# A change to a kernel

A Trainium2 kernel in raw Bass. Each change is traced through the code before it is run; then its result is given, and at the end why.

## The inputs

From the reference program:

~~~python
kernel_name = 'mk_seq_postln_d1_jaxref_r4_c0add1'
_drawn_inputs = setup_inputs
def setup_inputs(seed: int=0):
    np.random.seed(seed)
    _w = jnp.asarray
    def _L0_attn_setup():
        import jax, jax.numpy as jnp
        import numpy as np
        HIDDEN = 256
        STATE = 16
        BATCH = 4
        SEQ = 1024
        LN_EPS = 1e-05
        key = jax.random.key(seed)
        k_x, k_a, k_b, k_c, k_d = jax.random.split(key, 5)
        x = jax.random.normal(k_x, (BATCH, SEQ, HIDDEN), dtype=jnp.float32)
        A = jax.random.normal(k_a, (STATE, STATE), dtype=jnp.float32) * 0.1
        B = jax.random.normal(k_b, (STATE, HIDDEN), dtype=jnp.float32) * 0.1
        C = jax.random.normal(k_c, (HIDDEN, STATE), dtype=jnp.float32) * 0.1
        D = jax.random.normal(k_d, (HIDDEN, HIDDEN), dtype=jnp.float32) * 0.1
        gamma = jnp.ones((HIDDEN,), dtype=jnp.float32)
        beta = jnp.zeros((HIDDEN,), dtype=jnp.float32)
        return {'x': x, 'A': A, 'B': B, 'C': C, 'D': D, 'gamma': gamma, 'beta': beta}
    _L0_attn_in = _L0_attn_setup()
    def _L0_ffn_setup():
        import jax, jax.numpy as jnp
        import numpy as np
        BLOCK = 16
        _GRID = jnp.array([0.0, 0.5, 1.0, 1.5, 2.0, 3.0, 4.0, 6.0], dtype=jnp.float32)
        _MID = jnp.array([0.25, 0.75, 1.25, 1.75, 2.5, 3.5, 5.0], dtype=jnp.float32)
        def fp4_quant_dequant(x):
            shape = x.shape
            xb = x.reshape(shape[:-1] + (shape[-1] // BLOCK, BLOCK))
            scale = jnp.max(jnp.abs(xb), axis=-1, keepdims=True) / 6.0
            scale = jnp.maximum(scale, jnp.float32(1e-12))
            xn = xb / scale
            idx = jnp.searchsorted(_MID, jnp.abs(xn))
            q = _GRID[idx] * jnp.sign(xn) * scale
            return q.reshape(shape)
        def fp4_linear(x, w):
            xq = fp4_quant_dequant(x)
            wq = fp4_quant_dequant(w)
            return jnp.einsum('bsk,nk->bsn', xq, wq)
        key = jax.random.key(seed)
        k1, k2, k3, k4 = jax.random.split(key, 4)
        H, I = (256, 704)
        x = jax.random.normal(k1, (4, 1024, H), dtype=jnp.float32)
        w_gate = jax.random.normal(k2, (I, H), dtype=jnp.float32) * 0.02
        w_up = jax.random.normal(k3, (I, H), dtype=jnp.float32) * 0.02
        w_down = jax.random.normal(k4, (H, I), dtype=jnp.float32) * 0.02
        return {'x': x, 'w_gate': w_gate, 'w_up': w_up, 'w_down': w_down}
    _L0_ffn_in = _L0_ffn_setup()
    _d = {'L0_attn_x': _L0_attn_in['x'], 'L0_attn_A': _L0_attn_in['A'], 'L0_attn_B': _L0_attn_in['B'], 'L0_attn_C': _L0_attn_in['C'], 'L0_attn_D': _L0_attn_in['D'], 'L0_attn_gamma': _L0_attn_in['gamma'], 'L0_attn_beta': _L0_attn_in['beta'], 'L0_ffn_w_gate': _L0_ffn_in['w_gate'], 'L0_ffn_w_up': _L0_ffn_in['w_up'], 'L0_ffn_w_down': _L0_ffn_in['w_down']}
    _x0 = _d['L0_attn_x']
    _d['L0_attn_x'] = jax.random.normal(jax.random.fold_in(jax.random.key(seed), 1), (4, 2048, 256), dtype=_x0.dtype)
    del _x0
    return _d
def setup_inputs(seed=0):
    import zlib
    import numpy as np
    out = dict(_drawn_inputs(seed))
    spreads = {'L0_attn_gamma': (1.0, 0.2), 'L0_attn_beta': (0.0, 0.1)}
    factors = {}
    for name, (base, spread) in spreads.items():
        noise = np.random.default_rng([zlib.crc32(name.encode()), seed]).standard_normal(out[name].shape)
        drawn = base * np.exp(spread * noise) if base else spread * noise
        out[name] = jnp.asarray(drawn.astype(out[name].dtype))
    for name, factor in factors.items():
        out[name] = (out[name] * factor).astype(out[name].dtype)
    return out
~~~

## The kernel

This version passes the check below. Parts that the changes do not touch are left out, as marked.

~~~python
from contextlib import ExitStack
import concourse.bass as bass
from concourse import mybir
F32 = mybir.dt.float32
F32R = mybir.dt.float32r
ALU = mybir.AluOpType
ACT = mybir.ActivationFunctionType
AX_X = mybir.AxisListType.X
P = 128
CHUNK = 8
SUPER = 8
BLOCK = 16
# ... lines 13 to 18 left out
def ssm_fp4_ffn(nc, x, A, B, C, D, gamma, beta, w_gate, w_up, w_down, out):
# ... lines 20 to 42 left out
    NKD = len(KD)
# ... lines 44 to 49 left out
    W_GROUPS = [(0, "gu", 0, 2), (1, "gu", 2, 2), (1, "gu", 4, 2), (2, "gu", 6, 2), (2, "gu", 8, 1),
                (3, "gu", 9, 2), (4, "dA", 0, 0), (4, "dB", 0, 0), (5, "dA", 1, 0), (5, "dB", 1, 0)]
# ... lines 52 to 58 left out
    with ExitStack() as ctx:
        def sb(name, shape, dt=F32):
            return ctx.enter_context(nc.sbuf_tensor(name, shape, dt))
        def bank(name):
            return ctx.enter_context(nc.psum_tensor(name, [P, 512], F32))
        def sem(name):
            return ctx.enter_context(nc.semaphore(name))
        ident = sb("ident", [P, P])
        neg_half = sb("neg_half", [P, 1])
        eps = sb("eps", [P, 1])
        unread = sb("unread", [P, 1])
# ... lines 70 to 84 left out
        bRaw = sb("bRaw", [N, H])
        csum = sb("csum", [P, 4])
        power = sb("power", [N, 2 * SQUARES, N])
        qRev = sb("qRev", [N, CHUNK + 1, N])
        gPair = sb("gPair", [P, KH, 3 * N])
        tMat = sb("tMat", [P, P])
        sRev = sb("sRev", [N, 2 * SUPER, N])
        fLast = sb("fLast", [N, CHUNKS])
        carry = sb("carry", [N, BATCH, SPB + 1])
        enter = sb("enter", [P, SUPERS])
        FREE = 2 * W_COLS
        scratch = sb("scratch", [P, FREE + 17 * H])
        wX = scratch[:, 0:W_COLS]
        wM = scratch[:, W_COLS:2 * W_COLS]
        wAm = sb("wAm", [P, 3, W_COLS // BLOCK])
        wTwice = sb("wTwice", [P, KH, P])
        def view(at, width, copies):
            assert at + width <= FREE + 17 * H
            part = scratch[:, at:at + width]
            return part if copies == 1 else part.rearrange("p (b k) -> p b k", b=copies)
        DOWN = WG_ROWS * H
        x1 = view(0, CHUNK * H, CHUNK)
        hAm = view(CHUNK * H, 4 * FB, 4)
        hSc = view(CHUNK * H + 4 * FB, 4 * FB, 4)
        hRc = view(CHUNK * H + 8 * FB, 4 * FB, 4)
        outTile = view(DOWN, RING * H, RING)
        hTail = view(DOWN + RING * H, 2 * P, 2)
        silu = view(W_COLS, 2 * FF, 2)
        hx = view(W_COLS + 2 * FF, 2 * FF, 2)
        hq = view(W_COLS + DOWN, 2 * FF, 2)
        xTile = view(FREE, RING * H, RING)
        xb = view(FREE + 4 * H, RING * H, RING)
        x1p = view(FREE + 8 * H, RING * H, RING)
        xq = view(FREE + 12 * H, 2 * H, 2)
        xm = view(FREE + 14 * H, 2 * H, 2)
        junk = view(FREE + 16 * H, H, 1)
        assert CHUNK * H + 12 * FB <= DOWN and 4 * FF <= DOWN
        xtHi = sb("xtHi", [P, 2, KH, P], F32R)
        xtLo = sb("xtLo", [P, 2, KH, P], F32R)
        htHi = sb("htHi", [P, 2, NKD, P], F32R)
        htLo = sb("htLo", [P, 2, NKD, P], F32R)
        xtTile = sb("xtTile", [P, RING, KH, P])
        stTile = sb("stTile", [P, RING, P], F32R)
        tHi = sb("tHi", [P, 2, KH, P], F32R)
        tLo = sb("tLo", [P, 2, KH, P], F32R)
        qPad = htHi[:, :, 0:SUPER // 2, :].bitcast(F32)
        cHi = xtHi[0:N, 0, :, :].rearrange("p c k -> p (c k)")
        cLo = xtLo[0:N, 0, :, :].rearrange("p c k -> p (c k)")
        nr2t = sb("nr2t", [P, CHUNK]); nr3t = sb("nr3t", [P, CHUNK])
        ms1 = sb("ms1", [P, CHUNK]); ve1t = sb("ve1t", [P, CHUNK]); rs1 = sb("rs1", [P, CHUNK])
        sum2 = sb("sum2", [P, CHUNK]); nm2t = sb("nm2t", [P, CHUNK]); ss2 = sb("ss2", [P, CHUNK])
        ve2t = sb("ve2t", [P, CHUNK]); rs2 = sb("rs2", [P, CHUNK])
        sum3 = sb("sum3", [P, CHUNK]); nm3t = sb("nm3t", [P, CHUNK]); ss3 = sb("ss3", [P, CHUNK])
        ve3t = sb("ve3t", [P, CHUNK]); rs3 = sb("rs3", [P, CHUNK])
        xAm = sb("xAm", [P, 4, HB]); xSc = sb("xSc", [P, 4, HB]); xRc = sb("xRc", [P, 4, HB])
        gu = ctx.enter_context(nc.psum_tensor("gu", [P, 3 * 512], F32))
        yb = bank("yb")
        turned = ctx.enter_context(nc.psum_tensor("turned", [P, 2 * 512], F32))
        grid = ctx.enter_context(nc.psum_tensor("grid", [P, 2 * 512], F32))
        GU_CUTS = [(0, 512), (512, 1024), (1024, GU)]
        amH = gu[:, GU:GU + FB]
        xt = turned[:, 0:H]
        ht = turned[:, H:H + NKD * P]
        db = turned[:, 512:512 + H]
        hm = grid[:, 0:FF]
        pwBank = gu[:, 0:512]
        gBank = [gu[:, 512:1024], grid[:, 0:512]]
        xtBank = [[yb[:, 0:512], gu[:, 1024:1536]], [grid[:, 0:512], gu[:, 1024:1536]]]
        dBank = turned[:, 512:1024]
        cBank = turned[:, 0:512]
        wbanks = [turned[:, 0:512], grid[:, 512:1024]]
        fBank = [gu[:, 512:1024], turned[:, 512:1024]]
        chainBank = [gu[:, 0:512], grid[:, 0:512]]
# ... lines 158 to 164 stand in the diff
        s_sums = sem("s_sums"); s_sumc = sem("s_sumc"); s_local = sem("s_local"); s_tDiag = sem("s_tDiag"); s_tMat = sem("s_tMat"); s_dc = sem("s_dc"); s_last = sem("s_last"); s_wzero = sem("s_wzero"); s_wtwice = sem("s_wtwice")
        s_link = [sem("s_link0"), sem("s_link1")]; s_linkc = [sem("s_linkc0"), sem("s_linkc1")]
        s_st_ps = sem("s_st_ps"); s_sthi = sem("s_sthi"); s_states = sem("s_states")
        s_wmax = sem("s_wmax"); s_wsum = sem("s_wsum"); s_wam = sem("s_wam"); s_wxn = sem("s_wxn"); s_wm = sem("s_wm"); s_wg = sem("s_wg")
        s_wq = sem("s_wq"); s_wt = sem("s_wt"); s_whi = sem("s_whi"); s_wlo = sem("s_wlo")
        s_ld = [sem(f"s_ld{r}") for r in range(RING)]
        s_ldt = [sem(f"s_ldt{r}") for r in range(RING)]
        s_ldx = [sem(f"s_ldx{r}") for r in range(RING)]
        s_st = [sem(f"s_st{r}") for r in range(RING)]
        s_thi = sem("s_thi"); s_tlo = sem("s_tlo")
        s_y = sem("s_y"); s_sq1 = sem("s_sq1"); s_ve1 = sem("s_ve1"); s_pow1 = sem("s_pow1")
        s_nr2 = sem("s_nr2"); s_nr3 = sem("s_nr3")
        s_u = sem("s_u"); s_xb = sem("s_xb"); s_x1p = sem("s_x1p")
        s_nm2 = sem("s_nm2"); s_sq2 = sem("s_sq2"); s_ve2 = sem("s_ve2"); s_pow2 = sem("s_pow2")
        s_x1 = sem("s_x1"); s_amx = sem("s_amx"); s_xnx = sem("s_xnx"); s_mx = sem("s_mx")
        s_gx = sem("s_gx"); s_qx = sem("s_qx"); s_tx = sem("s_tx"); s_xhi = sem("s_xhi"); s_xlo = sem("s_xlo")
        s_gate = sem("s_gate"); s_up = sem("s_up"); s_silu = sem("s_silu"); s_h = sem("s_h")
        s_hi = sem("s_hi"); s_lo = sem("s_lo"); s_t = sem("s_t")
        s_amh = sem("s_amh"); s_xnh = sem("s_xnh"); s_mh = sem("s_mh"); s_gh = sem("s_gh"); s_qh = sem("s_qh")
        s_dn = sem("s_dn")
        s_r = sem("s_r"); s_nm3 = sem("s_nm3"); s_sq3 = sem("s_sq3"); s_ve3 = sem("s_ve3")
        s_pow3 = sem("s_pow3"); s_out = sem("s_out")
        s_xam = sem("s_xam"); s_xsc = sem("s_xsc"); s_xsum = sem("s_xsum")
        s_ham = sem("s_ham"); s_hsc = sem("s_hsc"); s_hsum = sem("s_hsum")
        s_dve = sem("s_dve")
        dve_own = [0]
        x_v = x.rearrange("b (h p t) d -> (b h) p t d", p=P, t=CHUNK)
        out_v = out.rearrange("b (h p t) d -> (b h) p t d", p=P, t=CHUNK)
        def blocks(ap):
            return ap.rearrange("p (b k) -> p b k", k=BLOCK)
        def each_block(ap, n):
            return ap.unsqueeze(2).to_broadcast([P, n, BLOCK])
        PEELED = 2
        def copied(eng, u):
            eng.wait_ge(s_xtc, sum(k not in VECTOR_COPIES for k in range(u + 1)))
            if min(VECTOR_COPIES) <= u:
                eng.wait_ge(s_xtcv, sum(k in VECTOR_COPIES for k in range(u + 1)))
        def run(eng, ops, first):
            last = max(lag for _, lag in ops)
            def step(h, i, inside):
                for op, lag in ops:
                    if inside or 0 <= CHUNK * h + i - lag < TILES:
                        op(h, i - lag)
            for h in range(PEELED):
                for i in range(CHUNK):
                    if CHUNK * h + i >= first:
                        step(h, i, False)
            with eng.Fori(PEELED, HALVES) as h:
                for i in range(CHUNK):
                    step(h, i, True)
            for i in range(last):
                step(HALVES, i, False)
        def done(h, m):
            return h * CHUNK + (m + 1)
        def done_dma(h, m):
            return h * (16 * CHUNK // RING) + 16 * (m // RING + 1)
        def w_target(g, low):
            _, what, k, n = W_GROUPS[g]
            src = wbanks[g % 2]
            if what == "gu":
                dst = (wguLo if low else wguHi)[:, :, k * P:(k + n) * P].rearrange("p c (r k) -> p r c k", k=P)
                return dst, src[:, 0:n * KH * P].rearrange("p (r c k) -> p r c k", r=n, c=KH)
            first = 0 if what == "dA" else KDA
            return ((wdLo if low else wdHi)[:, first:first + KDA, k * P:(k + 1) * P],
                    src[:, 0:KDA * P].rearrange("p (c k) -> p c k", k=P))
        TAIL = 5
        def is_late(h, m):
            return isinstance(h, int) and h * CHUNK + m >= TILES - TAIL
        HALF = KDA * P
        SPLIT = 1
        def is_last(h, m):
            return isinstance(h, int) and h * CHUNK + m >= TILES - SPLIT
        def part(h, m, k):
# ... lines 238 to 254 left out
        def as_f32(ap):
            return ap.bitcast(F32)
# ... lines 257 to 264 left out
        def _(sp):
# ... lines 266 to 297 left out
            sp.wait_ge(s_pad, 1)
            for q, part_ in enumerate((cHi, cLo, cHi)):
                sp.dma_start(as_f32(cStack[N * q:N * q + N, :]), as_f32(part_)).then_inc(s_cstack, 16)
            load_x(4)
            load_x(5)
            sp.wait_ge(s_qpad0, 1)
            for c in range(SUPER):
                r = SUPER - 1 - c
                sp.dma_start(qPad[N * r:N * r + N, c // 4, c % 4, :],
                             qRev[:, 0:CHUNK, :].rearrange("p a n -> p (a n)")).then_inc(s_qpad, 16)
# ... lines 308 to 319 left out
            def load_states(h, m):
# ... lines 321 to 328 left out
                for q, part_ in enumerate((statesHi, statesHi, statesLo)):
                    if isinstance(tile, int) and tile == 0 and q % 2 == 0:
                        sp.wait_ge(s_states if q else s_sthi, 1)
                    sp.dma_start(as_f32(stTile[N * q:N * q + N, r, :]), as_f32(part_[rows, cols])).then_inc(s_ld[r], 16)
# ... lines 333 to 356 left out
        def _(pool):
            nc.gpsimd.memset(neg_half[:, :], -0.5).then_inc(s_half, 1)
            nc.gpsimd.memset(ident[:, :], 0.0).then_inc(s_const, 1)
# ... lines 360 to 363 left out
            pool.wait_ge(s_const, 1)
            nc.gpsimd.affine_select(out=ident[:, :], in_=ident[:, :], compare_op=ALU.not_equal, fill=1.0,
                                    base=0, pattern=[[-1, P]], channel_multiplier=1).then_inc(s_const, 1)
            pool.wait_ge(s_const, 2)
            nc.gpsimd.tensor_copy(tMat[:, :], ident[:, :]).then_inc(s_tDiag, 1)
            nc.gpsimd.memset(qPad, 0.0).then_inc(s_qpad0, 1)
            nc.gpsimd.memset(as_f32(cStack[:, :]), 0.0)
            nc.gpsimd.memset(as_f32(stTile[:, :, :]), 0.0).then_inc(s_pad, 1)
# ... lines 372 to 389 left out
            def w_twice():
                pool.wait_ge(s_wlo, len(W_GROUPS))
                nc.gpsimd.tensor_copy(wdHi[REST:P, NKD - 1, :], as_f32(wdLo[REST:P, NKD - 1, :])).then_inc(s_wzero, 1)
                nc.gpsimd.tensor_copy(wdLo[0:REST, NKD - 1, :], as_f32(wdHi[0:REST, NKD - 1, :])).then_inc(s_wzero, 1)
                pool.wait_ge(s_wzero, 2)
                nc.gpsimd.memset(as_f32(wdLo[REST:P, NKD - 1, :]), 0.0).then_inc(s_wzero, 1)
# ... lines 396 to 410 left out
            def t_lo(h, m):
                pool.wait_ge(s_thi, done(h, m))
                nc.gpsimd.tensor_tensor(tLo[:, m % 2, :, :], tile_columns(h, m), as_f32(tHi[:, m % 2, :, :]),
# ... lines 414 to 511 left out
        def _(act):
# ... lines 513 to 531 left out
            act.wait_ge(s_half, 1)
            nc.scalar.activation(unread[:, :], neg_half[:, :], ACT.Silu)
            act.wait_ge(s_const, 2)
            def pw_init():
                act.wait_ge(s_small, 32)
                nc.scalar.copy(power[:, 0, :], aRaw[:, :]).then_inc(s_pwc, 1)
                nc.scalar.copy(qRev[:, CHUNK, :], ident[0:N, 0:N]).then_inc(s_pwc, 1)
                nc.scalar.copy(sRev[:, SUPER, :], ident[0:N, 0:N]).then_inc(s_pwc, 1)
# ... lines 540 to 550 left out
            def sums_copy(p):
                act.wait_ge(s_sums, BPP * (p + 1))
                nc.scalar.copy(as_f32(statesHi[:, p * 512:(p + 1) * 512]), fBank[p][:, :]).then_inc(s_sumc, 1)
# ... lines 554 to 598 left out
            def silu_gate(h, m):
                act.wait_ge(s_gate, done(h, m))
                nc.scalar.activation(silu[:, m % 2, :], gu[:, 0:FF], ACT.Silu).then_inc(s_silu, 1)
# ... lines 602 to 711 left out
            xt_copy(29)
            xt_copy(30)
            nm2(0, 0)
            xt_copy(31)
            sq2(0, 0)
            mean_square(0, 1)
            ve2(0, 0)
            ve1(0, 1)
            t_hi(0, 3)
            nr2(0, 0)
            norm2(0, 0)
            sums_copy(1)
            w_hi(8)
            nm2(0, 1)
            sq2(0, 1)
            last_states(1)
            x_abs(0, 0)
            ve2(0, 1)
            mean_square(0, 2)
            w_hi(9)
            ve1(0, 2)
            nr2(0, 1)
            t_hi(0, 4)
            norm2(0, 1)
            x_hi(0, 0)
            nm2(0, 2)
            sq2(0, 2)
            ve2(0, 2)
            mean_square(0, 3)
            x_abs(0, 1)
            t_hi(0, 5)
            ve1(0, 3)
            nr2(0, 2)
            norm2(0, 2)
            silu_gate(0, 0)
            nm2(0, 3)
            x_hi(0, 1)
            sq2(0, 3)
            x_abs(0, 2)
            ve2(0, 3)
            mean_square(0, 4)
            t_hi(0, 6)
            ve1(0, 4)
            nr2(0, 3)
            norm2(0, 3)
            silu_gate(0, 1)
            nm2(0, 4)
            x_hi(0, 2)
            sq2(0, 4)
            x_abs(0, 3)
            ve2(0, 4)
            nr2(0, 4)
            norm2(0, 4)
            h_abs(0, 0)
            mean_square(0, 5)
            t_hi(0, 7)
            ve1(0, 5)
            states_hi(1)
            h_abs(0, 1)
            silu_gate(0, 2)
            nm2(0, 5)
            x_abs(0, 4)
            h_hi(0, 0)
            mean_square(0, 6)
            sq2(0, 5)
            ve1(0, 6)
            ve2(0, 5)
            x_hi(0, 3)
            run(act, [(norm3, 11), (nm3, 9), (sq3, 9), (nr2, 3), (norm2, 3), (t_hi, 0), (h_hi, 7), (h_abs, 6),
                      (silu_gate, 5), (nm2, 2), (x_hi, 4), (sq2, 2), (nr3, 10), (ve2, 2), (mean_square, 1),
                      (x_abs, 3), (ve1, 1), (ve3, 9)], FILLED["act"])
        @block.vector
        def _(dve):
            def own(ins):
# ... lines 786 to 791 stand in the diff
                own(nc.vector.tensor_reduce(csum[:, 0:KH], dBank.rearrange("p (c k) -> p c k", c=KH), AX_X, ALU.add))
                own(nc.vector.tensor_scalar(csum[:, KH:2 * KH], csum[:, 0:KH], -1.0 / H, None, ALU.mult))
                for c in range(KH):
                    bias = csum[:, KH + c:KH + c + 1]
                    own(nc.vector.tensor_scalar(dHi[:, c, :], dBank[:, c * H:(c + 1) * H], bias, None, ALU.add))
                    ins = nc.vector.scalar_tensor_tensor(out=dLo[:, c, :], in0=dBank[:, c * H:(c + 1) * H], scalar=bias,
                                                         in1=as_f32(dHi[:, c, :]), op0=ALU.add, op1=ALU.subtract)
                ins.then_inc(s_dDone, 1)
                dve.wait_ge(s_dT, 2)
                own(nc.vector.tensor_reduce(csum[0:N, 0:1], cBank[0:N, 0:H], AX_X, ALU.add))
                own(nc.vector.tensor_scalar(csum[0:N, 1:2], csum[0:N, 0:1], -1.0 / H, None, ALU.mult))
                own(nc.vector.tensor_scalar(cHi, cBank[0:N, 0:H], csum[0:N, 1:2], None, ALU.add))
                nc.vector.scalar_tensor_tensor(out=cLo, in0=cBank[0:N, 0:H], scalar=csum[0:N, 1:2], in1=as_f32(cHi),
                                               op0=ALU.add, op1=ALU.subtract).then_inc(s_dDone, 1)
            def xt_copy(u):
                dve.wait_ge(s_xt, u + 1)
                nc.vector.tensor_copy(x_columns(u), xtBank[u // 16][u % 2]).then_inc(s_xtcv, 1)
            def w_max(k):
                at, n = W_PIECES[k]
                b0, nb = at // BLOCK, n // BLOCK
                for q, (first, count) in enumerate(((0, 1), (1, 3), (2, 1), (4, 1))):
                    if k == first:
                        dve.wait_ge(s_wload[q], 16 * count)
                nc.vector.tensor_reduce(wAm[:, 0, b0:b0 + nb], blocks(wX[:, at:at + n]), AX_X, ALU.max,
                                        apply_absolute_value=True).then_inc(s_wmax, 1)
            def w_recip(k):
                at, n = W_PIECES[k]
                b0, nb = at // BLOCK, n // BLOCK
                am, sc, up_ = (wAm[:, q, b0:b0 + nb] for q in range(3))
                dve.wait_ge(s_wmax, k + 1)
                nc.vector.tensor_scalar(sc, am, SIXTH, MIN_SCALE, ALU.mult, ALU.max)
                own(nc.vector.tensor_scalar(up_, am, SIXTH_UP, MIN_SCALE, ALU.mult, ALU.max))
                nc.vector.reciprocal(am, up_).then_inc(s_wam, 1)
            def w_sum(k):
                at, n = W_PIECES[k]
                wx, wm = wX[:, at:at + n], wM[:, at:at + n]
                dve.wait_ge(s_wm, k + 1)
                nc.vector.scalar_tensor_tensor(out=wx, in0=wm, scalar=LEAST, in1=wx, op0=ALU.max,
                                               op1=ALU.add).then_inc(s_wsum, 1)
            def w_grid(k):
                at, n = W_PIECES[k]
                wx, wm = wX[:, at:at + n], wM[:, at:at + n]
                dve.wait_ge(s_wsum, k + 1)
                nc.vector.scalar_tensor_tensor(out=wm, in0=wm, scalar=LEAST, in1=wx, op0=ALU.max,
                                               op1=ALU.subtract, reverse1=True).then_inc(s_wg, 1)
            def w_lo(g):
                dve.wait_ge(s_whi, g + 1)
                hi, _ = w_target(g, 0)
                dst, src = w_target(g, 1)
                nc.vector.tensor_tensor(dst, src, as_f32(hi), ALU.subtract).then_inc(s_wlo, 1)
            def link(p, k):
                bank_ = chainBank[p]
                ent = enter[:, p * SPP:(p + 1) * SPP]
                mine = carry[:, p * BPP:(p + 1) * BPP, :]
                dve.wait_ge(s_link[p], k + 1)
                if k == 0:
                    ins = nc.vector.tensor_copy(ent, bank_[:, 0:SPP])
                elif k == 1:
                    dve.wait_ge(s_last, p + 1)
                    ins = nc.vector.tensor_tensor(mine[:, :, 1:], by_batch(bank_[0:N, 0:SPP]),
                                                  last_chunks(p, SUPER - 1), ALU.add)
                elif k < ROUNDS + 2:
                    d = 2 ** (k - 2)
                    ins = nc.vector.tensor_tensor(mine[:, :, 1 + d:], mine[:, :, 1 + d:],
                                                  by_batch(bank_[0:N, 0:SPP])[:, :, 0:SPB - d], ALU.add)
                else:
                    ins = nc.vector.tensor_tensor(ent, ent, bank_[:, 0:SPP], ALU.add)
                ins.then_inc(s_linkc[p], 1)
            def states_lo(p):
                dve.wait_ge(s_sthi, p + 1)
                cols = slice(p * 512, (p + 1) * 512)
                nc.vector.tensor_tensor(statesLo[:, cols], fBank[p][:, :], as_f32(statesHi[:, cols]),
                                        ALU.subtract).then_inc(s_states, 1)
            def scale_gamma(h, m):
# ... lines 866 to 899 left out
            def x_lo(h, m):
                dve.wait_ge(s_xhi, done(h, m))
                nc.vector.tensor_tensor(xtLo[:, m % 2, :, :].rearrange("p c k -> p (c k)"), xt,
                                        as_f32(xtHi[:, m % 2, :, :]).rearrange("p c k -> p (c k)"),
                                        ALU.subtract).then_inc(s_xlo, 1)
            def times_up(h, m):
                dve.wait_ge(s_silu, done(h, m))
                dve.wait_ge(s_up, done(h, m))
                nc.vector.tensor_tensor(hx[:, m % 2, :], silu[:, m % 2, :], gu[:, FF:GU], ALU.mult).then_inc(s_h, 1)
# ... lines 909 to 942 left out
            def h_lo(h, m):
                if not is_last(h, m):
                    dve.wait_ge(s_hi, done(h, m))
                if is_last(h, m):
                    for k in range(2):
                        dve.wait_ge(s_hi, part(h, m, k))
                        part_ = slice(KDA * k, KDA * (k + 1))
                        nc.vector.tensor_tensor(htLo[:, m % 2, part_, :].rearrange("p c k -> p (c k)"), last_ht[k],
                                                as_f32(htHi[:, m % 2, part_, :]).rearrange("p c k -> p (c k)"),
                                                ALU.subtract).then_inc(s_lo, 1)
                    return
                nc.vector.tensor_tensor(htLo[:, m % 2, :, :].rearrange("p c k -> p (c k)"), ht,
                                        as_f32(htHi[:, m % 2, :, :]).rearrange("p c k -> p (c k)"),
# ... lines 956 to 1012 left out
            xt_copy(28)
            w_lo(6)
            scale_gamma(0, 0)
            add_x(0, 0)
            scale_gamma(0, 1)
            x_max(0, 0)
            add_x(0, 1)
            x_scale(0, 0)
            w_lo(7)
            x_recip(0, 0)
            w_lo(8)
            x_sum(0, 0)
            x_grid(0, 0)
            w_lo(9)
            link(1, 0)
            scale_gamma(0, 2)
            x_max(0, 1)
            add_x(0, 2)
            x_scale(0, 1)
            x_lo(0, 0)
            x_recip(0, 1)
            link(1, 1)
            x_sum(0, 1)
            x_grid(0, 1)
            link(1, 2)
            scale_gamma(0, 3)
            x_max(0, 2)
            add_x(0, 3)
            x_scale(0, 2)
            x_recip(0, 2)
            x_lo(0, 1)
            times_up(0, 0)
            link(1, 3)
            x_sum(0, 2)
            h_max(0, 0)
            x_grid(0, 2)
            h_scale(0, 0)
            link(1, 4)
            h_recip(0, 0)
            x_max(0, 3)
            scale_gamma(0, 4)
            x_scale(0, 3)
            add_x(0, 4)
            link(1, 5)
            x_recip(0, 3)
            x_lo(0, 2)
            times_up(0, 1)
            link(1, 6)
            h_max(0, 1)
            x_sum(0, 3)
            h_scale(0, 1)
            link(1, 7)
            x_grid(0, 3)
            h_recip(0, 1)
            x_max(0, 4)
            h_sum(0, 0)
            x_scale(0, 4)
            h_grid(0, 0)
            x_recip(0, 4)
            states_lo(1)
            scale_gamma(0, 5)
            h_sum(0, 1)
            add_x(0, 5)
            h_grid(0, 1)
            times_up(0, 2)
            h_lo(0, 0)
            x_sum(0, 4)
            h_max(0, 2)
            x_lo(0, 3)
            h_scale(0, 2)
            h_recip(0, 2)
            add_x1(0, 0)
            run(dve, [(x_grid, 2), (scale_gamma, 0), (x_max, 1), (add_x, 0), (x_scale, 1), (h_lo, 5), (x_recip, 1),
                      (h_sum, 4), (times_up, 3), (h_grid, 4), (x_lo, 2), (h_max, 3), (add_x1, 5), (h_scale, 3),
# ... lines 1087 to 1096 stand in the diff
                    for k in range(KH):
                        ins = nc.tensor.transpose(dBank[:, c * H + k * P:c * H + (k + 1) * P],
                                                  dRaw[:, k, c * P:(c + 1) * P], ident[:, :])
                ins.then_inc(s_dT, 1)
                for k in range(KH):
                    ins = nc.tensor.transpose(cBank[0:N, k * P:(k + 1) * P], cRaw[:, k, :], ident[:, :])
                ins.then_inc(s_dT, 1)
            def pw(e):
                return power[:, 2 * e, :]
            def pwT(e):
                return power[:, 2 * e + 1, :]
            def powers(e):
                pe.wait_ge(s_pwc, POWER_COPIES[e])
                if e == 0:
                    nc.tensor.transpose(pwBank[0:N, 0:N], aRaw[:, :], ident[0:N, 0:N]).then_inc(s_pw, 1)
                    return
                nc.tensor.matmul(pwBank[0:N, 0:N], pwT(e - 1), pw(e - 1), start=True, stop=True)
                ins = nc.tensor.matmul(pwBank[0:N, N:2 * N], pw(e - 1), pwT(e - 1), start=True, stop=True)
                if e <= LOG_C + LOG_S:
                    rev, e0 = (qRev, e) if e <= LOG_C else (sRev, e - LOG_C)
                    n_new = 2 ** (e0 - 1)
                    ins = nc.tensor.matmul(pwBank[0:N, 2 * N:(2 + n_new) * N], pw(e - 1),
                                           rev[:, CHUNK - n_new:CHUNK, :].rearrange("p a n -> p (a n)"),
                                           start=True, stop=True)
                ins.then_inc(s_pw, 1)
            def g_products():
                pe.wait_ge(s_pwc, POWER_COPIES[LOG_C + 1])
                for c in range(KH):
                    nc.tensor.matmul(gBank[c][:, 0:2 * N], bRaw[:, c * P:(c + 1) * P],
                                     qRev[:, CHUNK - 1:CHUNK + 1, :].rearrange("p a n -> p (a n)"),
                                     start=True, stop=True).then_inc(s_g, 1)
            def x_transposes(u):
                h, t = u // 4, 2 * (u % 4)
                if u % 4 == 0:
                    pe.wait_ge(s_xload[h], 16)
                if u == 16:
                    pe.wait_ge(s_gc, KH)
                if u >= 2:
                    copied(pe, u - 2)
                to = xtBank[u // 16][u % 2]
                for q in range(2 * KH):
                    ins = nc.tensor.transpose(to[:, q * P:(q + 1) * P], xT[:, h, t + q // KH, q % KH, :], ident[:, :])
                ins.then_inc(s_xt, 1)
            def w_transposes(g):
                piece, what, k, n = W_GROUPS[g]
                pe.wait_ge(s_wq, piece + 1)
                if g == 0:
                    pe.wait_ge(s_dDone, 2)
                if g >= 2:
                    pe.wait_ge(s_wlo, g - 1)
                to = wbanks[g % 2]
                if what == "gu":
                    for q in range(n * KH):
                        at = k * H + q * P
                        ins = nc.tensor.transpose(to[:, q * P:(q + 1) * P], wM[:, at:at + P], ident[:, :])
                else:
                    for q, row in enumerate(KD[:KDA] if what == "dA" else KD[KDA:]):
                        at = WG_ROWS * H + k * FF + row
                        if row + P <= FF:
                            ins = nc.tensor.transpose(to[:, q * P:(q + 1) * P], wM[:, at:at + P], ident[:, :])
                            continue
                        pe.wait_ge(s_wtwice, k + 1)
                        ins = nc.tensor.transpose(to[:, q * P:(q + 1) * P], wTwice[:, k, :], ident[:, :])
                ins.then_inc(s_wt, 1)
            def pair_sums(b):
                pe.wait_ge(s_gc, KH)
                copied(pe, 4 * KH * (b + 1) - 1)
                if b % BPP == 0:
                    pe.wait_ge(s_dDone, 1)
                cols = slice(b % BPP * CPB, (b % BPP + 1) * CPB)
                for late in range(2):
                    for c in range(KH):
                        for q in range(CHUNK // 2):
                            t = CHUNK - 2 - 2 * q + late
# ... lines 1171 to 1176 left out
            def chunk_states(p):
                pe.wait_ge(s_sumc, p + 1)
                pe.wait_ge(s_tMat, 16 * (CHUNK // 2 - 1))
                nc.tensor.matmul(fBank[p][:, :], tMat[:, :], as_f32(statesHi[:, p * 512:(p + 1) * 512]),
# ... lines 1181 to 1183 left out
            def link(p, k):
                to = chainBank[p]
                mine = carry[:, p * BPP:(p + 1) * BPP, :]
                if k == 0:
                    pe.wait_ge(s_last, p + 1)
                    pe.wait_ge(s_pwc, POWER_COPIES[LOG_C + LOG_S + 1])
                    copied(pe, GROUPS - 2 if p else 0)
                    for c in range(SUPER - 1):
                        ins = nc.tensor.matmul(to[:, 0:SPP], flat(sRev[:, 2 + c:2 + c + SUPER, :]), last_chunks(p, c),
                                               start=(c == 0), stop=(c == SUPER - 2))
                    ins.then_inc(s_link[p], 1)
                    return
                pe.wait_ge(s_linkc[p], k)
                if k == 1:
                    nc.tensor.matmul(to[0:N, 0:SPP], pwT(LOG_C), enter[0:N, p * SPP:(p + 1) * SPP],
                                     start=True, stop=True).then_inc(s_link[p], 1)
                elif k < ROUNDS + 2:
                    pe.wait_ge(s_pwc, POWER_COPIES[LOG_C + LOG_S + k - 1])
                    nc.tensor.matmul(to[0:N, 0:SPP], pwT(LOG_C + LOG_S + k - 2), mine[:, :, 1:],
                                     start=True, stop=True).then_inc(s_link[p], 1)
                elif k == ROUNDS + 2:
                    nc.tensor.matmul(to[:, 0:SPP], flat(sRev[:, 1:1 + SUPER, :]), mine[:, :, 0:SPB],
                                     start=True, stop=True).then_inc(s_link[p], 1)
                else:
                    pe.wait_ge(s_qpad, 16 * SUPER)
                    cols = fBank[p][:, :].rearrange("p (s c) -> p s c", c=SUPER)
                    for c in range(SUPER):
                        ins = nc.tensor.matmul(cols[:, :, c], qPad[:, c // 4, c % 4, :], enter[:, p * SPP:(p + 1) * SPP],
                                               start=False, stop=True, skip_group_check=True)
                    ins.then_inc(s_st_ps, 1)
            def split_products(to, terms, first=True, last=True):
                passes = [(l, r) for (lh, ll), (rh, rl) in terms for l, r in ((lh, rh), (lh, rl), (ll, rh))]
                for q, (l, r) in enumerate(passes):
                    ins = nc.tensor.matmul(to, l, r, start=(first and q == 0), stop=(last and q == len(passes) - 1))
                return ins
            def layer(h, m):
                r = m % RING
                tile = h * CHUNK + m
                if isinstance(tile, int) and tile == 0:
                    copied(pe, 15)
                    pe.wait_ge(s_cstack, 48)
                pe.wait_ge(s_tlo, done(h, m))
                pe.wait_ge(s_ld[r], 3 * done_dma(h, m))
                if not isinstance(tile, int) or tile >= 1:
                    pe.wait_ge(s_x1p, done(h, m - 1))
                nc.tensor.matmul(yb[:, 0:H], stTile[:, r, :], cStack[:, :], start=True, stop=False)
                split_products(yb[:, 0:H], [((tHi[:, m % 2, c, :], tLo[:, m % 2, c, :]), (dHi[:, c, :], dLo[:, c, :]))
                                            for c in range(KH)], first=False).then_inc(s_y, 1)
            def x_turn(h, m):
                tile = h * CHUNK + m
                pe.wait_ge(s_qx, done(h, m))
                if not isinstance(tile, int) or tile >= 3:
                    pe.wait_ge(s_lo, done(h, m - 3))
                elif tile == 0:
                    pe.wait_ge(s_wlo, len(W_GROUPS))
                for c in range(KH):
                    ins = nc.tensor.transpose(xt[:, c * P:(c + 1) * P], xm[:, m % 2, c * P:(c + 1) * P], ident[:, :])
                ins.then_inc(s_tx, 1)
            def ffn_up(k):
                first, last = GU_CUTS[k]
                def op(h, m):
                    tile = h * CHUNK + m
                    if k == 0:
                        pe.wait_ge(s_xlo, done(h, m))
                    if not isinstance(tile, int) or tile >= 1:
                        pe.wait_ge([s_silu, s_h, s_hsc][k], done(h, m - 1))
                    elif k == 0:
                        pe.wait_ge(s_linkc[0], LINKS - 1)
                        pe.wait_ge(s_pwc, POWER_COPIES[SQUARES])
                    elif k == 1:
                        pe.wait_ge(s_states, 1)
                    else:
                        copied(pe, GROUPS - 1)
                    ins = split_products(gu[:, first:last],
                                         [((xtHi[:, m % 2, c, :], xtLo[:, m % 2, c, :]),
                                           (wguHi[:, c, first:last], wguLo[:, c, first:last])) for c in range(KH)])
                    if k >= 1:
                        ins.then_inc([s_gate, s_up][k - 1], 1)
# ... lines 1262 to 1275 stand in the diff
                    if not is_late(h, m - 1):
                        pe.wait_ge(s_r, done(h, m - 1))
                else:
                    pe.wait_ge(s_states, PAIRS)
                if isinstance(tile, int) and tile + 2 >= TILES:
                    pe.wait_ge(s_xlo, TILES)
                else:
                    pe.wait_ge(s_xlo, done(h, m + 2))
                for q, row in enumerate(KD):
                    rows = hq[:, m % 2, row:row + P] if q < NKD - 1 else hTail[:, m % 2, :]
                    if is_last(h, m):
                        if q == KDA:
                            ins.then_inc(s_t, 1)
                            pe.wait_ge(s_qh, part(h, m, 1))
                            if is_last(h, m - 1):
                                pe.wait_ge(s_lo, part(h, m - 1, 1))
                        at = q % KDA * P
                        ins = nc.tensor.transpose(last_ht[q // KDA][:, at:at + P], rows, ident[:, :])
                        continue
                    ins = nc.tensor.transpose(ht[:, q * P:(q + 1) * P], rows, ident[:, :])
                ins.then_inc(s_t, 1)
            def ffn_down(h, m):
                tile = h * CHUNK + m
                if isinstance(tile, int) and tile == 0:
                    pe.wait_ge(s_wzero, 3)
                to = down_bank(h, m)
                if is_late(h, m):
                    pe.wait_ge(s_x1p, TILES)
# ... lines 1304 to 1310 stand in the diff
                if is_last(h, m):
                    split_products(to, terms[0:KDA], last=False)
                    pe.wait_ge(s_lo, part(h, m, 1))
                    split_products(to, terms[KDA:], first=False, last=False)
                else:
                    split_products(to, terms, last=False)
                nc.tensor.matmul(to, htHi[:, m % 2, NKD - 1, :], wdHi[:, NKD - 1, :], start=False, stop=False)
# ... lines 1318 to 1338 stand in the diff
            powers(6)
            x_transposes(4)
            x_transposes(5)
            powers(7)
            x_transposes(6)
            x_transposes(7)
            powers(8)
            powers(9)
            pair_sums(0)
            powers(10)
            x_transposes(8)
            x_transposes(9)
            x_transposes(10)
            x_transposes(11)
            w_transposes(0)
            x_transposes(12)
            x_transposes(13)
            x_transposes(14)
            x_transposes(15)
            pair_sums(1)
            w_transposes(1)
            chunk_states(0)
            x_transposes(16)
            w_transposes(2)
            link(0, 0)
            x_transposes(17)
            x_transposes(18)
            link(0, 1)
            w_transposes(3)
            link(0, 2)
            x_transposes(19)
            link(0, 3)
            x_transposes(20)
            link(0, 4)
            link(0, 5)
            link(0, 6)
            x_transposes(21)
            link(0, 7)
            x_transposes(22)
            x_transposes(23)
            link(0, 8)
            pair_sums(2)
            w_transposes(4)
            x_transposes(24)
            x_transposes(25)
            w_transposes(5)
            x_transposes(26)
            x_transposes(27)
            w_transposes(6)
            layer(0, 0)
            x_transposes(28)
            x_transposes(29)
            w_transposes(7)
            x_transposes(30)
            x_transposes(31)
            layer(0, 1)
            pair_sums(3)
            w_transposes(8)
            chunk_states(1)
            layer(0, 2)
            w_transposes(9)
            link(1, 0)
            x_turn(0, 0)
            link(1, 1)
            layer(0, 3)
            gu0(0, 0)
            link(1, 2)
            gu1(0, 0)
            x_turn(0, 1)
            gu2(0, 0)
            link(1, 3)
            layer(0, 4)
            gu0(0, 1)
            link(1, 4)
# ... lines 1413 to 1450 left out
~~~

## The check

Each version is built for the chip and then run in the instruction-level simulator with its race detector on. The run must end, and the outputs must be finite and agree with the reference within bounds. A version can fail by a data race, a semaphore race, a deadlock, NaN or inf, wrong values, a read of memory that it has not written, or a refusal by the build. The simulator fills memory that was never written with NaN and refuses most reads of bytes that still belong to an earlier tile. The race detector takes semaphore waits and drains, with what follows from them, as order. Queue order serves between TensorE's matmuls and transposes, except in the row-tile case below; on another engine it does not order a compute instruction's write after an earlier compute instruction's read, whatever the distance. It also counts as data races, when nothing orders them, two engines on one PSUM bank and 32-partition quadrant, reads included; two matmuls from different row tiles of one tiling mode into one bank and quadrant; and two Pool instructions in which different Q7 cores both read or both write the same 16 partitions, the cores being counted from each operand's start partition. A wait on an engine's compute instruction covers its earlier compute instructions. Most reads of SBUF or PSUM bytes last written under another tensor's name are refused, padding included.

## Change 1, to the kernel above

~~~diff
--- before.py
+++ after.py
@@ -158,7 +158,7 @@
         s_small = sem("s_small"); s_bcast = sem("s_bcast")
         s_wload = [sem(f"s_wload{q}") for q in range(4)]
         s_xload = [sem(f"s_xload{h}") for h in range(HALVES)]
-        s_const = sem("s_const"); s_half = sem("s_half"); s_qpad0 = sem("s_qpad0"); s_qpad = sem("s_qpad"); s_cstack = sem("s_cstack"); s_pad = sem("s_pad")
+        s_const = sem("s_const"); s_half = sem("s_half"); s_ones = sem("s_ones"); s_qpad0 = sem("s_qpad0"); s_qpad = sem("s_qpad"); s_cstack = sem("s_cstack"); s_pad = sem("s_pad")
         s_dT = sem("s_dT"); s_dDone = sem("s_dDone")
         s_pw = sem("s_pw"); s_pwc = sem("s_pwc"); s_g = sem("s_g"); s_gc = sem("s_gc")
         s_xt = sem("s_xt"); s_xtc = sem("s_xtc"); s_xtcv = sem("s_xtcv")
@@ -786,6 +786,7 @@
                 dve_own[0] += 1
                 ins.then_inc(s_dve, 1)
                 dve.wait_ge(s_dve, dve_own[0])
+            nc.vector.memset(as_f32(htLo[:, 0, 0, :]), 1.0).then_inc(s_ones, 1)
             dve.wait_ge(s_const, 2)
             def d_prep():
                 dve.wait_ge(s_dT, 1)
@@ -1087,10 +1088,10 @@
                       (x_sum, 1), (h_recip, 3)], FILLED["dve"])
         @block.tensor
         def _(pe):
-            pe.wait_ge(s_const, 2)
-            def busy(n):
+            ones = as_f32(htLo[:, 0, 0, :])
+            def unread(n, to):
                 for _ in range(n):
-                    nc.tensor.matmul(wbanks[1][:, 0:P], ident[:, :], ident[:, :], start=True, stop=True)
+                    nc.tensor.matmul(to[:, 0:P], ones, ones, start=True, stop=True)
             def d_and_c():
                 pe.wait_ge(s_dc, 32)
                 for c in range(KH):
@@ -1262,14 +1263,11 @@
                 return op
             def is_ending(h, m):
                 return isinstance(h, int) and h * CHUNK + m >= TILES - 3
-            def unread(to):
-                for _ in range(4):
-                    nc.tensor.matmul(to[:, 0:P], ident[:, :], ident[:, :], start=True, stop=True)
             def h_turn(h, m):
                 tile = h * CHUNK + m
                 if is_ending(h, m) and tile >= TILES - 2:
                     pe.wait_ge(s_silu, TILES)
-                    unread(gu)
+                    unread(4, gu)
                 pe.wait_ge(s_qh, part(h, m, 0) if is_last(h, m) else done(h, m))
                 if not isinstance(tile, int) or tile >= 1:
                     pe.wait_ge(s_lo, part(h, m - 1, 0) if is_last(h, m - 1) else done(h, m - 1))
@@ -1304,7 +1302,7 @@
                     if is_late(h, m - 1):
                         pe.wait_ge(s_r, done(h, m - 1))
                 if is_ending(h, m):
-                    unread(to)
+                    unread(4, to)
                 pe.wait_ge(s_lo, part(h, m, 0) if is_last(h, m) else done(h, m))
                 terms = [((htHi[:, m % 2, q, :], htLo[:, m % 2, q, :]), (wdHi[:, q, :], wdLo[:, q, :]))
                          for q in range(NKD - 1)]
@@ -1318,21 +1316,24 @@
                 nc.tensor.matmul(to, htLo[:, m % 2, NKD - 1, :], wdLo[:, NKD - 1, :], start=False,
                                  stop=True).then_inc(s_dn, 1)
             gu0, gu1, gu2 = (ffn_up(k) for k in range(3))
-            busy(10)
+            unread(12, wbanks[1])
+            pe.wait_ge(s_const, 2)
             d_and_c()
             powers(0)
-            busy(1)
+            unread(1, wbanks[1])
+            unread(1, wbanks[1])
             powers(1)
-            busy(1)
+            unread(1, wbanks[1])
+            unread(1, wbanks[1])
             powers(2)
-            busy(1)
+            unread(1, wbanks[1])
             powers(3)
-            busy(1)
+            unread(1, wbanks[1])
             g_products()
             x_transposes(0)
             x_transposes(1)
             powers(4)
-            busy(1)
+            unread(1, wbanks[1])
             powers(5)
             x_transposes(2)
             x_transposes(3)
~~~

### Trace

1. The hunks, in order.
 - Semaphores: `s_ones` is added beside `s_const`, `s_half`.
 - Vector prologue: `nc.vector.memset(as_f32(htLo[:, 0, 0, :]), 1.0).then_inc(s_ones, 1)` is put before `dve.wait_ge(s_const, 2)`. It writes SBUF `htLo`, half 0, block 0, 128 fp32 columns.
 - Tensor prologue: `pe.wait_ge(s_const, 2)` and `busy` go; `ones = as_f32(htLo[:, 0, 0, :])` and `unread(n, to)` come, with matmuls `ones` by `ones` into `to[:, 0:P]`.
 - The old `unread(to)` on `ident` goes; `h_turn` calls `unread(4, gu)`.
 - `ffn_down` calls `unread(4, to)`.
 - Tensor program: `busy(10)` becomes `unread(12, wbanks[1])`, then `pe.wait_ge(s_const, 2)`; single `busy(1)` calls become one or two `unread(1, wbanks[1])`.

2. Semaphore `s_ones`: the increment is `.then_inc(s_ones, 1)` on the memset. Who waits? In the diff, no `+` line contains `wait_ge(s_ones`. The Tensor block, printed from `def _(pe):` on, runs `ones = as_f32(...)`, definitions, then `gu0, gu1, gu2 = ...`, `unread(12, wbanks[1])`, `pe.wait_ge(s_const, 2)`. The body of `unread` holds only a loop and `nc.tensor.matmul`. Lines left out inside that block before its first calls (1171 to 1176, 1181 to 1183) lie in `pair_sums` and between the printed part of `chunk_states` and `link`, among function definitions, which are called later. So no Tensor wait stands before the first matmul.

3. First matmul, trip by trip. On Tensor, instruction 1 of the block is matmul 0 of `unread(12, ...)`: it reads `htLo[:, 0, 0, :]` as both operands, with nothing awaited. On Vector, the memset is the first printed instruction of its block, also with nothing awaited before it. The two engines have their own instruction streams and synchronise only through semaphores, as the Trainium skill's architecture page states.
 Could something else order them? The remaining candidate is `s_const`, waited for only after the twelve matmuls, and raised by Pool on `ident`; it does not follow from the memset. A barrier ahead of the blocks would precede both accesses alike and so order neither before the other.
 Is there a previous writer of `htLo` in the same name? `qPad` is a view of `htHi`, not of `htLo`. Printed writers of `htLo` are `h_lo` on Vector, much later. The memset is thus the sole early writer seen.
 The write and the twelve reads are unordered: a data race with RAW direction, present on every schedule as far as order goes.

4. Which report is met first? If the matmul is simulated before the memset has finished, it reads unwritten SBUF, which is NaN filled, so a G refusal is a rival. The memset covers 128 elements at one per cycle at 0.96 GHz, about 133 ns plus fixed cost by the Vector page. The Tensor engine starts at once with loading of weights, reading the same bytes; each printed stream puts its access first, so the read likely falls before the write has landed. Whether the simulator refuses the uninitialised operand or the detector flags the pair first depends on when each is tested. NaN in `wbanks[1]` would in any case be scratch, overwritten by a later `start=True` product or transpose. With the stated check, a read of never-written memory is a named failure, and the pair is also a race.

5. Does the wait perhaps sit in Vector's order with other things later? The later single `unread(1, wbanks[1])` calls come after `d_and_c()` and `powers(0)`. `powers(0)` waits `s_pwc`, raised by Scalar, whose prologue awaits `s_half` and `s_const`, printed: no Vector increment. `d_and_c` waits `s_dc`, with its raiser left out. Some later link from Vector (`s_dDone`, awaited in `w_transposes(0)`) covers the memset, since a wait on an engine's compute instruction covers its earlier compute instructions; that serves only matmuls issued afterwards.

6. Late `unread(4, gu)` in `h_turn` and `unread(4, to)` in `ffn_down`. These now read `htLo[:, 0, 0, :]`, which `h_lo` rewrites every even tile. With 8 × 2048 rows / 1024, `TILES` is 64 if a tile is 128 rows (`x_v` gives 8 groups of 8). `is_ending` then covers 61, 62, 63.
 Tile 62 writes half 0 through `h_lo(62)`. `ffn_down(62)`: `unread(4, to)` stands before `pe.wait_ge(s_lo, done(h, m))`, so it reads half 0 while `h_lo` of tile 62 may be writing it. In `h_turn(62)`, Tensor waits `s_lo` only for tile 61 before its transposes and then raises `s_t`; `h_lo(62)` waits `s_hi`, which the Scalar engine raises once `h_hi` has its transposes. So after `h_turn(62)`, Vector may write `htLo[:, 0, ...]` with Tensor's `unread` for tile 62 in flight. A second race, on the same bytes.
 For `ffn_down(61)`, reading half 0 while `h_lo(62)` needs `h_turn(62)`: the schedule of calls at the tail is left out, so this one stays open.
 The old operand `ident` was never rewritten after `s_const` reached 2, so the hazard is new here.

7. Early overwrite: `h_lo(0, 0)` writes half 0 after `s_hi`, which follows `h_turn(0, 0)`, later on the Tensor queue than all warm-up matmuls. Matmuls complete in program order, so those reads precede that write. That place is closed by `dve.wait_ge(s_hi, done(h, m))`.

8. Legality of the new operands. `htLo` is F32R; `as_f32` bitcasts to F32, 128 partitions by 128 columns, both sides F32, into `wbanks[1] = grid[:, 512:1024]`, columns 0 to 127. The output is one bank. `ident` was F32 too. Memset on an fp32 SBUF view is a legal Vector operation. The redefinition of `unread` inside the Tensor block shadows the tile `unread` that Scalar uses, but it is local to `_(pe)`, so `nc.scalar.activation(unread[:, :], ...)` is untouched.

9. Bank `wbanks[1]` is `grid[:, 512:1024]`. Warm-up writes there come only from Tensor, before `w_transposes(1)`; its readers `w_hi`, `w_lo` wait on `s_wt`. No collision appears. More matmuls add no semaphore counts, and the moved `s_const` wait still precedes `d_and_c`, which reads `ident`. Nothing can hang: no wait was added.

10. Weighing. The certain fault is the missing `s_ones` wait between the Vector memset and the first twelve matmuls. Two forms are possible: a data race, or a read of unwritten bytes where the matmul runs ahead of the memset. The tail race of step 6 comes much later. Which of the first two is named depends on timing: Tensor and Vector both start at once, and a matmul has no wait before its read. The detector names an unordered write and read as a race whatever the timing, yet the unwritten read would be met at the very first Tensor instruction, before the conflicting write is even recorded as done. Against that, if the simulator enters the memset's bytes when it begins, the refusal does not arise and the race is all that remains. The race is certain on every schedule, the refusal only on some, so a data race is the forecast, with the unwritten read as the rival.

Verdict before the run: it fails with a data race (chance of passing: 3 in 100).

### Result

The version failed with a data race.

~~~text
RaceCondition: Single-core race (core 0)
WRITE(htLo) without proper synchronization with prior op READ(htLo) which is PE instruction #4, but this WRITE is only synchronized with PE instructions through #0.
Prior Instruction I-3245 :  PE Matmult out=[dt.float32@grid_set+512:[[1024, 128], [1, 128]]] in=[dt.float32@htLo_set:[[1536, 128], [1, 128]], dt.float32@htLo_set:[[1536, 128], [1, 128]]] start_tensor_calc=True stop_tensor_calc=True tile_size=(128, 128) tile_position=(0, 0) 
Current Instruction I-2219 : DVE Memset out=[dt.float32@htLo_set:[[1536, 128], [1, 128]]] mode=Const constant=1065353216  update:S[s_ones]++1
~~~

## Trying a fix

Step 3 found this: I-3245, PE instruction #4, reads `htLo` into `grid` at 512, unordered with DVE memset I-2219, which raises `s_ones` to 1. The warm-up needs that wait. Step 6's tail reads of the rewritten `htLo` need `ident`, which stays constant.

~~~diff
--- before.py
+++ after.py
@@ -1090,7 +1090,7 @@
         def _(pe):
             ones = as_f32(htLo[:, 0, 0, :])
-            def unread(n, to):
+            def unread(n, to, by=ones):
                 for _ in range(n):
-                    nc.tensor.matmul(to[:, 0:P], ones, ones, start=True, stop=True)
+                    nc.tensor.matmul(to[:, 0:P], by, by, start=True, stop=True)
             def d_and_c():
                 pe.wait_ge(s_dc, 32)
@@ -1268,5 +1268,5 @@
                 if is_ending(h, m) and tile >= TILES - 2:
                     pe.wait_ge(s_silu, TILES)
-                    unread(4, gu)
+                    unread(4, gu, ident[:, :])
                 pe.wait_ge(s_qh, part(h, m, 0) if is_last(h, m) else done(h, m))
                 if not isinstance(tile, int) or tile >= 1:
@@ -1303,5 +1303,5 @@
                         pe.wait_ge(s_r, done(h, m - 1))
                 if is_ending(h, m):
-                    unread(4, to)
+                    unread(4, to, ident[:, :])
                 pe.wait_ge(s_lo, part(h, m, 0) if is_last(h, m) else done(h, m))
                 terms = [((htHi[:, m % 2, q, :], htLo[:, m % 2, q, :]), (wdHi[:, q, :], wdLo[:, q, :]))
@@ -1317,4 +1317,5 @@
                                  stop=True).then_inc(s_dn, 1)
             gu0, gu1, gu2 = (ffn_up(k) for k in range(3))
+            pe.wait_ge(s_ones, 1)
             unread(12, wbanks[1])
             pe.wait_ge(s_const, 2)
~~~

The memset waits for nothing, so `s_ones` reaches 1 and no deadlock arises. All warm-up reads then follow the write, and `h_lo(0, 0)` follows them through `s_hi`. The tail matmuls read `ident` as in the passing version, after `s_const` reached 2. No memory or semaphore is added. What remains is a left-out early access to `htLo` or to the scratch bank, which seems unlikely. Chance of passing: 93 in 100.

The patched version passed the check.

The run confirms that the early wait and the tail operand together pass; it was not on a chip. The wait cures the reported race and gives up the warm-up's overlap with the memset, while the early start ahead of `s_const` stays. The tail matmuls return to `ident`, giving up that part of the change; no run tested this hunk alone, so its need is not proven. No other printed place needs mending.

## Why change 1 failed

The deciding rule is the check's: waits and drains, with what follows from them, order two engines. Before the change, `pe.wait_ge(s_const, 2)` stood ahead of each warm-up matmul, and `ident` was not rewritten.

On a chip the unordered read would be real, but likely harmless to the outputs (not run): `w_transposes(1)` overwrites the scratch bank before its readers, and `h_lo` rewrites `htLo` later.

The trace in hindsight. The forecast was right. Steps 2 and 3 decided it.

Step 3's "RAW direction" is not what was reported: the message has WRITE after a prior READ. Step 6's "8 × 2048 rows / 1024" gives 16; 64 comes from 4 × 2048 / 128.

Step 6's second race rests on left-out call order. `h_turn(63)` could put `pe.wait_ge(s_lo, done(h, m - 1))` ahead of `ffn_down(62)`. Yet its own `unread(4, gu)` precedes that wait, so a race is likely in either order (not run). The patched version lacks it, since those calls read `ident`.

Steps 4 and 10 left open whether unwritten bytes would be refused first; the result reports the race.

Step 9 says that `w_hi` and `w_lo` wait on `s_wt`. The printed `w_lo` waits on `s_whi`, and the body of `w_hi` is left out.

To carry over. When a change adds a semaphore increment for a new operand's initialisation, find, before the operand's first reader on another engine, a wait on it or on something that is itself ordered after the initialisation. If the operand borrows a working buffer, check every later reader against that buffer's rewrites.
